# A change to a kernel

A Trainium2 kernel in Tile. Each change is traced through the code before it is run; then its result is given, and at the end why.

## The inputs

From the reference program:

~~~python
kernel_name = 'mk_gnn_ffn_d4_gnn_r16_f70b1a'
~~~

The reference program's inputs, by name, type and shape:

~~~text
x: float32 [3125, 256]
src: int32 [103125]
dst: int32 [103125]
edge_attr_64: float32 [103125, 64]
edge_type_8: int32 [103125]
edge_weight: float32 [103125]
node_type_4: int32 [3125]
L0_gnn_w: float32 [256, 256]
L0_gnn_b: float32 [256]
L0_ffn_sW1: float32 [256, 256]
L0_ffn_sb1: float32 [256]
L0_ffn_sW2: float32 [256, 128]
L0_ffn_sb2: float32 [128]
L0_ffn_sW3: float32 [128, 256]
L0_ffn_sb3: float32 [256]
L0_ffn_eW1: float32 [4, 256, 128]
L0_ffn_eb1: float32 [4, 128]
L0_ffn_eW2: float32 [4, 128, 64]
L0_ffn_eb2: float32 [4, 64]
L0_ffn_eW3: float32 [4, 64, 256]
L0_ffn_eb3: float32 [4, 256]
L0_ffn_gW: float32 [256, 4]
L0_ffn_gb: float32 [4]
L1_gnn_k_linears: float32 [4, 256, 256]
L1_gnn_q_linears: float32 [4, 256, 256]
L1_gnn_v_linears: float32 [4, 256, 256]
L1_gnn_a_linears: float32 [4, 256, 256]
L1_gnn_relation_att: float32 [8, 4, 64, 64]
L1_gnn_relation_msg: float32 [8, 4, 64, 64]
L1_gnn_relation_pri: float32 [8, 4]
L1_gnn_skip: float32 [4]
L1_ffn_gamma: float32 [256]
L1_ffn_beta: float32 [256]
L1_ffn_Wr: float32 [256, 8]
L1_ffn_br: float32 [8]
L1_ffn_W1: float32 [8, 256, 512]
L1_ffn_b1: float32 [8, 512]
L1_ffn_W2: float32 [8, 512, 256]
L1_ffn_b2: float32 [8, 256]
L2_gnn_Wq: float32 [256, 256]
L2_gnn_Wk: float32 [256, 256]
L2_gnn_Wv: float32 [256, 256]
L2_gnn_W1: float32 [64, 256]
L2_gnn_b1: float32 [256]
L2_gnn_W2: float32 [256, 8]
L2_gnn_b2: float32 [8]
L2_gnn_Wo: float32 [256, 256]
L2_gnn_bo: float32 [256]
L2_ffn_Wr: float32 [256, 8]
L2_ffn_br: float32 [8]
L2_ffn_ln_g: float32 [8, 256]
L2_ffn_ln_b: float32 [8, 256]
L2_ffn_W1: float32 [8, 256, 1024]
L2_ffn_b1: float32 [8, 1024]
L2_ffn_W2: float32 [8, 1024, 256]
L2_ffn_b2: float32 [8, 256]
L3_gnn_W: float32 [256, 256]
L3_gnn_a_src: float32 [256]
L3_gnn_a_dst: float32 [256]
L3_gnn_bias: float32 [256]
L3_ffn_Wr: float32 [256, 8]
L3_ffn_br: float32 [8]
L3_ffn_W1: float32 [8, 256, 256]
L3_ffn_b1: float32 [8, 256]
L3_ffn_g1: float32 [8, 256]
L3_ffn_be1: float32 [8, 256]
L3_ffn_m1: float32 [8, 256]
L3_ffn_v1: float32 [8, 256]
L3_ffn_W2: float32 [8, 256, 256]
L3_ffn_b2: float32 [8, 256]
L3_ffn_g2: float32 [8, 256]
L3_ffn_be2: float32 [8, 256]
L3_ffn_m2: float32 [8, 256]
L3_ffn_v2: float32 [8, 256]
L3_ffn_Wo: float32 [8, 256, 256]
L3_ffn_bo: float32 [8, 256]
~~~

## The kernel

This version passes the check below. Parts that the changes do not touch are left out, as marked.

~~~python
from contextlib import ExitStack
import concourse.bass as bass
import concourse.tile as tile
from concourse import mybir
from concourse.masks import make_identity
F = mybir.dt.float32
I32 = mybir.dt.int32
U32 = mybir.dt.uint32
AF = mybir.ActivationFunctionType
OP = mybir.AluOpType
AX = mybir.AxisListType
BF = mybir.dt.bfloat16
PSUM = bass.MemoryType.PSUM
DRAM = bass.MemoryType.DRAM
P = 128
N, NT = 3125, 25
NP = NT * P
E, ET = 103125, 808
EP = ET * P
C = 8
NCH = ET // C
D = 256
GROUPS = [list(range(t, min(t + 4, NT))) for t in range(0, NT, 4)]
SUM_TABLES = 4
SOFTMAX_TABLES = 8
BIG = 1e30
SKIPPED = 1 << 20
CAPS = [
    67, 44, 42, 40, 39, 38, 37, 36, 36, 35, 34, 34, 33, 33, 32, 31, 31, 30, 30, 29, 28, 27, 26, 25, 22,
]
OFFS = [sum(CAPS[:i]) for i in range(NT)]
KS = sum(CAPS)
KMAX = 44
CH = 4
STEP = 2048
BATCHES = [*(range(i, i + 5) for i in range(0, 20, 5)), range(20, 23), range(23, NT)]
# ... lines 37 to 40 left out
class Net:
    def __init__(self, ctx, tc, a, out):
        self.tc, self.nc, self.a, self.out = tc, tc.nc, a, out
        nc = self.nc
        keep = self.keep = ctx.enter_context(tc.tile_pool(name="keep", bufs=1))
        self.x = keep.tile([P, NT, D], F, name="x")
        self.ident = keep.tile([P, P], F, name="ident")
        make_identity(nc, self.ident)
        self.before = keep.tile([P, P], F, name="before")
# ... lines 50 to 59 left out
        self.row_et = keep.tile([P, KS], I32, name="row_et")
        self.row_src = keep.tile([P, KS], I32, name="row_src")
        self.weight = keep.tile([P, KS], F, name="weight")
        dram = ctx.enter_context(tc.tile_pool(name="keep_d", bufs=1, space=DRAM))
# ... lines 64 to 120 left out
    def layernorm(self, pool, src, name, out=None):
# ... lines 122 to 182 left out
    def groups_transposed(self, pool, psum, z, name, scale=None, shift=None):
# ... lines 184 to 220 left out
        nc.vector.tensor_reduce(m, s, axis=AX.X, op=OP.max)
# ... lines 222 to 225 left out
        nc.vector.tensor_reduce(m, s, axis=AX.X, op=OP.add)
        nc.vector.reciprocal(m, m)
        nc.vector.tensor_tensor(s, s, m.unsqueeze(2).to_broadcast([P, nt, n_out]), op=OP.mult)
# ... lines 229 to 231 left out
        at = pool.tile([P, nt, 8], U32, name="top_i")
# ... lines 233 to 253 left out
    def by_places(self, pool, places, w):
        nc, nt, parts = self.nc, w.shape[2], []
        for k in range(2):
# ... lines 257 to 260 left out
            parts.append(h)
        nc.vector.tensor_tensor(parts[0], parts[0], parts[1], op=OP.add)
        return parts[0]
    def top2_weights(self, pool, v):
        return self.by_places(pool, *self.top2(pool, v))
    def gather(self, pool, name, table, index):
        t = pool.tile([P, table.shape[1]], F, name=name)
        self.nc.gpsimd.indirect_dma_start(
            out=t, out_offset=None, in_=table,
            in_offset=bass.IndirectOffsetOnAxis(ap=index, axis=0),
# ... lines 271 to 278 left out
    def repeated(self, pool, rows, col_f, ch):
        nc = self.nc
        cnt = pool.tile([P, C], F, name="rep_cnt")
        for c in range(C):
            scr = pool.tile([P, P], F, name="rep_scr")
            nc.vector.scalar_tensor_tensor(
                scr, rows[:, c * P : (c + 1) * P], col_f[:, ch * C + c : ch * C + c + 1],
                self.before, op0=OP.is_equal, op1=OP.mult, accum_out=cnt[:, c : c + 1],
# ... lines 287 to 291 left out
        rows = self.edge_rows(pool, "dst", ch)
        rep = self.repeated(pool, rows, self.dst_f, ch)
        self.nc.vector.scalar_tensor_tensor(
            self.first_dst[:, cs], rep, float(SKIPPED), self.dst_f[:, cs], op0=OP.mult, op1=OP.add
        )
    def counting(self, pool):
        iota = pool.tile([P, P], F, name="iota")
        self.nc.gpsimd.iota(
            iota, pattern=[[1, P]], base=0, channel_multiplier=0,
# ... lines 301 to 307 stand in the diff
        w_col = sp.tile([P, ET], F, name="deg_w")
        nc.sync.dma_start(w_col, self.a["w_col"])
        part_i = sp.tile([P, 2, ET], I32, name="part_i")
        nc.vector.tensor_scalar(
            part_i[:, 0, :], src_i, 7, None, op0=OP.logical_shift_right
        )
        nc.vector.tensor_scalar(
            part_i[:, 1, :], src_i, P - 1, None, op0=OP.bitwise_and
        )
# ... lines 317 to 328 stand in the diff
            lo = wp.tile([P, C, P], F, name="lo")
            nc.vector.tensor_tensor(
                lo, iota.unsqueeze(1).to_broadcast([P, C, P]),
                part[:, 1, cs].unsqueeze(2).to_broadcast([P, C, P]), op=OP.is_equal,
            )
            nc.vector.tensor_tensor(
                hi, iota[:, :NT].unsqueeze(1).to_broadcast([P, C, NT]),
                part[:, 0, cs].unsqueeze(2).to_broadcast([P, C, NT]), op=OP.is_equal,
            )
            nc.vector.tensor_tensor(
                hi, hi, w_col[:, cs].unsqueeze(2).to_broadcast([P, C, NT]), op=OP.mult
# ... lines 340 to 348 left out
        nc.tensor.transpose(deg_p, deg_t, self.ident[:NT, :NT])
        pos = sp.tile([P, NT], F, name="deg_pos")
        nc.vector.tensor_scalar(pos, deg_p, 0.0, None, op0=OP.is_gt)
        nc.vector.tensor_scalar(dinv, deg_p, 1e-34, None, op0=OP.max)
        nc.scalar.activation(dinv, dinv, AF.Sqrt)
        nc.vector.reciprocal(dinv, dinv)
        nc.vector.tensor_tensor(dinv, dinv, pos, op=OP.mult)
    def gnn0_any(self):
        nc, tc, a = self.nc, self.tc, self.a
        with ExitStack() as ctx:
            self.load_edges(ctx.enter_context(tc.tile_pool(name="g0_edges", bufs=1)))
            pool = ctx.enter_context(tc.tile_pool(name="g0", bufs=1))
            dram = ctx.enter_context(tc.tile_pool(name="g0_dram", bufs=1, space=DRAM))
            table = dram.tile([NP, D], F, name="g0_table")
            sums = [dram.tile([NP + P, D], F, name=f"g0_sum{k}") for k in range(SUM_TABLES)]
            w_col = pool.tile([P, ET], F, name="w_col")
            nc.sync.dma_start(w_col, a["w_col"])
            b_all = self.row_of_all(pool, a["L0_gnn_b"], "g0_b")
            dinv = pool.tile([P, NT], F, name="dinv")
            spare = pool.tile([P, 1], F, name="spare")
            nc.gpsimd.iota(
# ... lines 370 to 398 left out
            with ExitStack() as sub:
                wp = sub.enter_context(tc.tile_pool(name="g0_w", bufs=8))
                psum = sub.enter_context(tc.tile_pool(name="g0_q", bufs=4, space=PSUM))
                for ch in range(NCH):
# ... lines 403 to 412 left out
                    for c in range(C):
                        t = ch * C + c
                        msg = self.gather(wp, "msg", table, self.dst_i[:, t : t + 1])
                        same = wp.tile([P, P], F, name="same")
# ... lines 417 to 424 left out
                        nc.gpsimd.indirect_dma_start(
                            out=sums[t % SUM_TABLES],
                            out_offset=bass.IndirectOffsetOnAxis(ap=to[:, c : c + 1], axis=0),
                            in_=u, in_offset=None, compute_op=OP.add,
                        )
            with ExitStack() as sub:
                wp = sub.enter_context(tc.tile_pool(name="g0_f", bufs=2))
                for g in GROUPS:
                    n = len(g)
                    parts = []
# ... lines 435 to 465 left out
    def edge_softmax(self, heads, q, q_idx, kv, kv_idx, tables, scale=None, more=None):
        nc, tc = self.nc, self.tc
        hd = D // heads
        width = heads * (hd + 1)
        with ExitStack() as sub:
# ... lines 471 to 473 left out
            extra = more(sub) if more else None
            for ch in range(NCH):
                rows = self.edge_rows(wp, "dst", ch)
                add = extra(ch) if extra else None
                for c in range(C):
# ... lines 479 to 481 left out
                    same = wp.tile([P, P], F, name="same")
# ... lines 483 to 497 left out
                    most = wp.tile([P, heads], F, name="most")
# ... lines 499 to 527 left out
                    av = acc[:, :width].rearrange("p (h d) -> p h d", h=heads)
# ... lines 529 to 533 left out
                    nc.gpsimd.indirect_dma_start(
                        out=tables[t % SOFTMAX_TABLES],
                        out_offset=bass.IndirectOffsetOnAxis(
# ... lines 537 to 542 left out
        rows = pool.tile([P, 4, SOFTMAX_TABLES, width], F, name="joined")
# ... lines 544 to 549 left out
    def join_softmax(self, pool, tables, heads, g):
        nc, n, hd = self.nc, len(g), D // heads
        width, kt = heads * (hd + 1), SOFTMAX_TABLES
        rows = self.load_rows(pool, tables, g, width + heads)
        most = pool.tile([P, 4, heads], F, name="j_most")[:, :n, :]
# ... lines 555 to 573 left out
        den = most
        nc.vector.tensor_scalar(den, v[:, :, :, hd], 1e-20, None, op0=OP.max)
        nc.vector.reciprocal(den, den)
        agg = pool.tile([P, 4, D], F, name="j_agg")[:, :n, :]
# ... lines 578 to 731 left out
    def gnn1_any(self):
        nc, tc, a = self.nc, self.tc, self.a
        heads, hd, n_rel = 4, 64, 8
        width = heads * (hd + 1)
        with ExitStack() as ctx:
            pool = ctx.enter_context(tc.tile_pool(name="g1", bufs=1))
            dram = ctx.enter_context(tc.tile_pool(name="g1_dram", bufs=1, space=DRAM))
# ... lines 739 to 896 left out
        wp = ctx.enter_context(tc.tile_pool(name=name + "_hw", bufs=2))
        psum = ctx.enter_context(tc.tile_pool(name=name + "_hp", bufs=2, space=PSUM))
# ... lines 899 to 924 left out
        both = pool.tile([P, NT, 8], F, name="sl_both")
        nc.vector.tensor_tensor(both, places[0], places[1], op=OP.add)
# ... lines 927 to 954 left out
        tiles = pool.tile([P, 8, 1], F, name="sl_t")
# ... lines 956 to 958 left out
        nc.vector.tensor_tensor(base, ends, tiles, op=OP.subtract)
        at = pool.tile([P, NT, 8], F, name="sl_at")
        nc.vector.tensor_tensor(at, upto, total, op=OP.subtract)
# ... lines 962 to 984 left out
        nc.vector.tensor_reduce(number, own, axis=AX.X, op=OP.add)
# ... lines 986 to 995 left out
        rows = pool.tile([P, SLOTS], I32, name="sl_rows")
        nc.vector.tensor_scalar(rows, number, float(P), lane, op0=OP.mult, op1=OP.add)
# ... lines 998 to 1001 left out
        with self.tc.tile_pool(name=name + "_x", bufs=1) as xp:
# ... lines 1003 to 1013 left out
    def chosen_experts(self, ctx, name, hidden, z, scale, shift, logits):
# ... lines 1015 to 1017 left out
        dram = ctx.enter_context(tc.tile_pool(name=name + "_cd", bufs=1, space=DRAM))
        result_d = dram.tile([SLOTS * SLOT, D], F, name="result_d")
        places, w = self.top2(pool, logits)
        with tc.tile_pool(name=name + "_cs", bufs=1, space=PSUM) as psum:
# ... lines 1022 to 1038 left out
        wp = ctx.enter_context(tc.tile_pool(name=name + "_cw", bufs=2))
# ... lines 1040 to 1155 left out
    def gnn2_any(self):
        nc, tc, a = self.nc, self.tc, self.a
        heads, hd = 8, 32
        width = heads * (hd + 1)
        with ExitStack() as ctx:
            pool = ctx.enter_context(tc.tile_pool(name="g2", bufs=1))
            dram = ctx.enter_context(tc.tile_pool(name="g2_dram", bufs=1, space=DRAM))
# ... lines 1163 to 1281 left out
    def gnn3_any(self):
        nc, tc, a = self.nc, self.tc, self.a
        kt = SOFTMAX_TABLES
        with ExitStack() as ctx:
            pool = ctx.enter_context(tc.tile_pool(name="g3", bufs=1))
            dram = ctx.enter_context(tc.tile_pool(name="g3_dram", bufs=1, space=DRAM))
# ... lines 1288 to 1344 left out
                        most = wp.tile([P, 1], F, name="most")
# ... lines 1346 to 1358 left out
                        same = wp.tile([P, P], F, name="same")
# ... lines 1360 to 1478 left out
    def plan(self):
        nc, tc, a = self.nc, self.tc, self.a
        with ExitStack() as ctx:
# ... lines 1482 to 1493 left out
            w_col = pool.tile([P, ET], F, name="w_col")
# ... lines 1495 to 1512 left out
            iota = self.counting(pool)
# ... lines 1514 to 1550 left out
            for t0 in range(0, NT, 5):
# ... lines 1552 to 1561 left out
                for t in range(t0, t0 + 5):
                    at = pool.tile([P, P], I32, name=f"dst_at{t}")
                    nc.gpsimd.indirect_dma_start(
                        out=at, out_offset=None, in_=dst_rows,
                        in_offset=bass.IndirectOffsetOnAxis(ap=tiles_i[:, t : t + 1], axis=0),
# ... lines 1567 to 1590 left out
            top = CAPS[0] + 1
# ... lines 1592 to 1692 left out
            for t0 in range(0, ET, P):
                n, sr = min(P, ET - t0), src_at[:, t0 // P, :]
                both = pool.tile([P, P, 2], F, name="both", bufs=2)
# ... lines 1696 to 1698 left out
                nc.vector.scalar_tensor_tensor(
                    both[:n, :, 0], sr[:n], 8.0, ps[:n, 0], op0=OP.mult, op1=OP.add
                )
                nc.scalar.copy(both[:n, :, 1], ps[:n, 1])
                nc.scalar.dma_start(
                    self.edge_d[t0 * P : (t0 + n) * P].rearrange("(t p) o -> t (p o)", p=P),
                    both[:n].rearrange("t p o -> t (p o)"),
                )
    def edge_scores(self, ctx):
        nc, tc, a, heads = self.nc, self.tc, self.a, 8
        pool = ctx.enter_context(tc.tile_pool(name="sc", bufs=1))
        wp = ctx.enter_context(tc.tile_pool(name="sc_w", bufs=2))
# ... lines 1711 to 1723 left out
        def steps():
            for e0 in range(0, EP, STEP):
                pairs = min(STEP, EP - e0) // 1024
# ... lines 1727 to 1735 left out
                for i in range(pairs):
                    h = wp.tile([P, 2, 2, 512], F, name="eh")
                    for f in range(2):
                        ps = ps_h.tile([P, 2, 512], F, name="ph")
                        for s in range(2):
                            half = slice(s * 64, (s + 1) * 64)
                            self.mm(
# ... lines 1743 to 1750 stand in the diff
                rows = 32 * runs
                for f in range(2):
                    for k in range(runs):
                        nc.tensor.matmul(
                            ps[32 * k : 32 * (k + 1)], w2[:, f, :], hs[k // 2][:, f, k % 2, :],
                            start=f == 0, stop=f == 1,
# ... lines 1757 to 1759 left out
                yield
                ps = ps_s.tile([P, 512], F, name="psc").rearrange("p (c n) -> p c n", c=4)
                for c in range(4):
                    nc.tensor.transpose(
                        ps[:, c, :rows], sc[:rows].rearrange("h (p c) -> h c p", c=4)[:, c, :],
                        self.ident[:rows, :rows],
                    )
                by_edge = wp.tile([P, 4, 4, heads], F, name="by_edge")
                nc.scalar.copy(
# ... lines 1769 to 1777 left out
                yield
        return steps()
    def into_order(self):
        for t in range(NT):
            self.nc.gpsimd.indirect_dma_start(
                out=self.x[:, t, :], out_offset=None, in_=self.x_d,
                in_offset=bass.IndirectOffsetOnAxis(ap=self.order_i[:, t : t + 1], axis=0),
            )
    def out_of_order(self):
        for t in range(NT):
            self.nc.gpsimd.indirect_dma_start(
                out=self.out,
                out_offset=bass.IndirectOffsetOnAxis(ap=self.order_i[:, t : t + 1], axis=0),
                in_=self.x[:, t, :], in_offset=None, bounds_check=N - 1, oob_is_err=False,
            )
    def to_table(self, table, rows, t):
        self.nc.gpsimd.indirect_dma_start(
            out=table,
            out_offset=bass.IndirectOffsetOnAxis(ap=self.order_i[:, t : t + 1], axis=0),
            in_=rows, in_offset=None,
        )
    def masks(self, pool):
        nc = self.nc
        col = pool.tile([P, CAPS[0]], F, name="col_no")
        nc.gpsimd.iota(
            col, pattern=[[1, CAPS[0]]], base=0, channel_multiplier=0,
# ... lines 1804 to 1806 left out
        for t, k in enumerate(CAPS):
            nc.vector.tensor_scalar(
                m[:, OFFS[t] : OFFS[t] + k], col[:, :k], self.count[:, t : t + 1], -BIG,
# ... lines 1810 to 1813 left out
    def parts():
        for t, k in enumerate(CAPS):
            n = -(-k // KMAX)
            size = -(-k // n)
            for i in range(n):
                k0 = i * size
                yield t, k0, min(size, k - k0), i == 0, i == n - 1
    def gnn0_ordered(self):
        nc, tc, a = self.nc, self.tc, self.a
        with ExitStack() as ctx:
            pool = ctx.enter_context(tc.tile_pool(name="o0", bufs=1))
            dram = ctx.enter_context(tc.tile_pool(name="o0_dram", bufs=1, space=DRAM))
            table = dram.tile([NP, D], F, name="o0_table")
# ... lines 1827 to 1830 left out
            dinv = pool.tile([P, NT], F, name="dinv")
            col = pool.tile([P, CAPS[0]], F, name="col_no")
            nc.gpsimd.iota(
                col, pattern=[[1, CAPS[0]]], base=0, channel_multiplier=0,
                allow_small_or_imprecise_dtypes=True,
            )
            row_at = pool.tile([P, 1], F, name="row_at")
            nc.gpsimd.iota(
                row_at, pattern=[[0, 1]], base=0, channel_multiplier=NP,
# ... lines 1840 to 1846 stand in the diff
                    cs = slice(OFFS[t], OFFS[t] + k)
                    got = mp.tile([P, CAPS[0], 2], F, name="got", bufs=5)
                    nc.gpsimd.indirect_dma_start(
                        out=got[:, :k, :].rearrange("p k o -> p (k o)"), out_offset=None,
                        in_=self.edge_d,
                        in_offset=bass.IndirectOffsetOnAxis(
                            ap=self.start_i[:, t : t + 1], axis=0
                        ),
                    )
                    nc.vector.tensor_copy(self.row_et[:, cs], got[:, :k, 0])
                    nc.vector.tensor_copy(self.weight[:, cs], got[:, :k, 1])
                    nc.vector.tensor_scalar(
                        self.row_src[:, cs], self.row_et[:, cs], 3, None,
                        op0=OP.logical_shift_right,
                    )
            def merge(batch):
                for t in batch:
                    k = CAPS[t]
                    cs = slice(OFFS[t], OFFS[t] + k)
# ... lines 1866 to 1869 left out
                    far = mp.tile([P, CAPS[0]], F, name="far", bufs=2)[:, :k]
                    nc.vector.tensor_scalar(
                        far, col[:, :k], count, float(SKIPPED), op0=OP.is_ge, op1=OP.mult
                    )
                    nc.vector.scalar_tensor_tensor(
                        place[:, cs], self.row_src[:, cs], row_at, far, op0=OP.add, op1=OP.add
# ... lines 1876 to 1896 stand in the diff
            def spread(columns):
                for t, k in columns:
                    at = OFFS[t] + k
                    nc.gpsimd.indirect_dma_start(
                        out=dense[t], out_offset=bass.IndirectOffsetOnAxis(
                            ap=place[:, at : at + 1], axis=0
                        ),
                        in_=pair[:, at, :], in_offset=None,
# ... lines 1905 to 1907 left out
            def rows_of(tiles):
                for t in tiles:
                    h_own[t] = self.gather(hp, "h_own", table, self.order_i[:, t : t + 1])
            phases = [*BATCHES[:-2], [*BATCHES[-2], *BATCHES[-1]]]
            h_own = {}
            def in_turn(p):
                if p < len(phases) - 1:
                    return [(t, k) for k in range(CAPS[phases[p][0]]) for t in phases[p] if k < CAPS[t]]
                cols = []
                slow = [(t, k) for k in range(CAPS[BATCHES[-1][0]]) for t in BATCHES[-1] if k < CAPS[t]]
                for k in range(CAPS[BATCHES[-2][0]]):
                    cols += [(t, k) for t in BATCHES[-2] if k < CAPS[t]] + slow[:1]
                    slow = slow[1:]
                return cols + slow
            def prepare(tiles, p):
                merge(tiles)
                if p < len(phases):
                    at, k = OFFS[tiles[-1]], CAPS[tiles[-1]]
# ... lines 1926 to 1939 left out
            iota = self.counting(pool)
            ctx.enter_context(tc.manual_schedule(engines={mybir.EngineType.Pool}))
            with ExitStack() as sub:
# ... lines 1943 to 1951 left out
                with ExitStack() as inner:
# ... lines 1953 to 1956 left out
                    nc.tensor.transpose(ps[:NT, 0, :P], self.type_f, self.ident)
                    type_t = ip.tile([NT, P], F, name="type_t")
                    nc.scalar.copy(type_t, ps[:NT, 0, :P])
                    nc.sync.dma_start(self.type_d.rearrange("(t p) -> t p", p=P), type_t)
                    mv, rs = self.moments(ip, self.x)
                    for g in GROUPS:
# ... lines 1963 to 1966 left out
                        nc.scalar.copy(zt[:, :, :n], ps[:, :, :n])
                        ps = psum.tile([P, 2, 512], F, name="tp")
                        ps = ps.rearrange("p a (b d) -> p (a b) d", d=D)
                        for j, t in enumerate(g):
                            cols = slice(j * P, (j + 1) * P)
# ... lines 1972 to 1978 stand in the diff
                    )
                nc.sync.dma_start(table.rearrange("(t p) d -> p t d", p=P), h)
                rows_of(phases[0])
                prepare(phases[1], 2)
            ap = ctx.enter_context(tc.tile_pool(name="o0_a", bufs=1))
# ... lines 1984 to 1987 left out
            def products(batch):
                first, last = batch is BATCHES[0], batch is BATCHES[-1]
                for fifth in FIFTHS:
                    n0, n = fifth[0] * P, len(fifth) * P
                    rows = []
                    for t in batch:
# ... lines 1994 to 1998 left out
                        rows.append(r)
                        number = np_.tile([P, n], BF, name="number")
                        nc.scalar.copy(number, r[:, :, 1])
# ... lines 2002 to 2004 left out
                    for b in fifth:
# ... lines 2006 to 2008 left out
                        if first:
                            nc.scalar.copy(acc[:, b, :], ps)
                        else:
                            nc.vector.tensor_tensor(acc[:, b, :], acc[:, b, :], ps, op=OP.add)
                        if last:
                            nc.vector.scalar_tensor_tensor(
                                acc[:, b, :], acc[:, b, :], dinv[:, b : b + 1], b_all,
# ... lines 2016 to 2026 left out
            for p in range(len(phases)):
                if p + 1 < len(phases):
                    run(p + 1, in_turn(p + 1))
                if p + 2 < len(phases):
                    prepare(phases[p + 2], p + 3)
                if p < len(phases) - 1:
                    products(BATCHES[p])
                else:
# ... lines 2035 to 2054 stand in the diff
                if t < NT:
                    q = wp.tile([P, D], F, name="q")
                    nc.sync.dma_start(q, q_d[t * P : (t + 1) * P])
                    q_ps = psu.tile([P, D], F, name="q_ps", bufs=2)
# ... lines 2059 to 2068 stand in the diff
                nonlocal held
                t, k0, k, first, final = part
                yield
                agg = wp.tile([P, D], F, name="agg", bufs=3)
                nc.scalar.copy(agg, u[:, 0, :])
                yield
                nc.vector.tensor_tensor(agg, agg, u[:, 1, :], op=OP.add)
                unread.remove(part)
                if not final:
                    held = (agg, most, den)
                    return
                if not first:
                    h_agg, h_most, h_den = held
                    top = wp.tile([P, heads], F, name="top")
                    nc.vector.tensor_tensor(top, most, h_most, op=OP.max)
                    for m, d, g in ((most, den, agg), (h_most, h_den, h_agg)):
                        nc.vector.tensor_tensor(m, m, top, op=OP.subtract)
                        nc.scalar.activation(m, m, AF.Exp)
                        nc.vector.tensor_tensor(d, d, m, op=OP.mult)
                        gv = g.rearrange("p (h d) -> p h d", h=heads)
                        nc.vector.tensor_tensor(
                            gv, gv, m.unsqueeze(2).to_broadcast([P, heads, hd]), op=OP.mult
                        )
                    nc.vector.tensor_tensor(den, den, h_den, op=OP.add)
                    nc.vector.tensor_tensor(agg, agg, h_agg, op=OP.add)
                nc.vector.tensor_scalar(den, den, 1e-20, None, op0=OP.max)
                nc.vector.reciprocal(den, den)
                av = agg.rearrange("p (h d) -> p h d", h=heads)
                nc.vector.tensor_tensor(
                    av, av, den.unsqueeze(2).to_broadcast([P, heads, hd]), op=OP.mult
                )
                yield
                yield from post(t, agg)
            def step_behind():
                while behind:
                    if next(behind[0], behind) is behind:
                        behind.pop(0)
                        continue
                    return
            def sum_up():
                while sums:
                    sums.pop(0)()
            def weighed(part, chunks, e, most):
                t, k0, k, first, final = part
                while unread:
                    sum_up()
                    step_behind()
                unread.append(part)
                den = wp.tile([P, heads], F, name="den", bufs=3)
                nc.vector.tensor_reduce(den, e, axis=AX.X, op=OP.add)
# ... lines 2119 to 2134 stand in the diff
                for _ in range(n):
                    while weigh and next(weigh[0], weigh) is weigh:
                        weigh.pop(0)
            load_q(0)
            for part in self.parts():
                t, k0, k, first, final = part
                q_ps = qs[t]
                s = wp.tile([P, heads, KMAX], F, name="s")
                chunks = []
                pace = 2 if k <= 9 * CH else 3
                for c0 in range(0, k, CH):
                    n = min(CH, k - c0)
                    kv = kvp.tile([P, CH, 2 * D], F, name="kv")
                    for c in range(n):
                        at = OFFS[t] + k0 + c0 + c
                        nc.gpsimd.indirect_dma_start(
                            out=kv[:, c, :], out_offset=None, in_=table,
                            in_offset=bass.IndirectOffsetOnAxis(ap=rows[:, at : at + 1], axis=0),
# ... lines 2153 to 2162 stand in the diff
                        kv[:, :n, :D], kv[:, :n, :D],
                        q_ps.unsqueeze(1).to_broadcast([P, n, D]), op=OP.mult,
                    )
                    nc.vector.tensor_reduce(
                        s[:, :, c0 : c0 + n].rearrange("p h c -> p c h"),
                        kv[:, :n, :D].rearrange("p c (h d) -> p c h d", h=heads),
                        axis=AX.X, op=OP.add,
                    )
                    step_weigh(pace)
                    chunks.append((c0, n, kv))
                while weigh:
                    step_weigh(1)
                sk = s[:, :, :k]
                nc.vector.tensor_tensor(sk, sk, extra(t, k0, k), op=OP.add)
                most = wp.tile([P, heads], F, name="most", bufs=3)
                nc.vector.tensor_reduce(most, sk, axis=AX.X, op=OP.max)
                nc.vector.tensor_scalar(most, most, -0.1 * BIG, None, op0=OP.max)
                nc.vector.tensor_tensor(
                    sk, sk, most.unsqueeze(2).to_broadcast([P, heads, k]), op=OP.subtract
                )
                e = psu.tile([P, 512], F, name="e")[:, : heads * k]
                e = e.rearrange("p (h c) -> p h c", h=heads)
                nc.scalar.activation(e, sk, AF.Exp)
                weigh.append(weighed(part, chunks, e, most))
            while weigh:
# ... lines 2188 to 2190 left out
            while behind:
                step_behind()
    def turned_tile(self, psum, wp, rows):
        ps = psum.tile([P, 2, D], F, name="o").rearrange("p a d -> p (a d)")
        ps = ps[:, :D].rearrange("p (c n) -> p c n", c=2)
        for c in range(2):
            self.nc.tensor.transpose(ps[:, c, :], rows[:, c * P : (c + 1) * P], self.ident)
        sb = wp.tile([P, 2, P], F, name="tt_sb")
        self.nc.scalar.copy(sb, ps)
        return sb
    def gnn1_weights(self, pool):
        nc, tc, a = self.nc, self.tc, self.a
        heads, hd, n_rel = 4, 64, 8
        with ExitStack() as ctx:
            dram = ctx.enter_context(tc.tile_pool(name="o1_att", bufs=1, space=DRAM))
# ... lines 2206 to 2209 left out
            wv = self.typed_weights(pool, a["L1_gnn_v_linears"], "wv")
# ... lines 2211 to 2243 left out
    def gnn1_tables(self, dram):
        nc, tc = self.nc, self.tc
        heads, hd, n_rel = 4, 64, 8
        kv_tab = self.kv_tab = dram.tile([NP * n_rel, 2 * D], F, name="o1_kv")
        kv_nodes = kv_tab.rearrange("(n r) d -> n (r d)", r=n_rel)
        q_d = self.q_d = dram.tile([NP, D], F, name="o1_q")
        with ExitStack() as sub:
# ... lines 2251 to 2255 left out
            wq, wk, wv, msg, att_k = (self.g1[k] for k in ("wq", "wk", "wv", "msg", "att_k"))
            def wide():
                return psum.tile([P, 2, 512], F, name="wide")
            for g in GROUPS:
# ... lines 2260 to 2298 left out
                for j, t in enumerate(g):
                    cols = slice(j * P, (j + 1) * P)
                    kvr = wp.tile([P, n_rel, 2 * D], F, name="kv_rows")
                    for o, w, to in ((kT, att_k, 0), (vT, msg, D)):
                        for c in range(2):
# ... lines 2304 to 2311 left out
                            ps = ps.rearrange("p s (r e) -> p s r e", e=hd)
                            if to:
                                nc.vector.tensor_copy(rows, ps)
                            else:
                                nc.scalar.copy(rows, ps)
                    self.to_table(kv_nodes, kvr.rearrange("p r d -> p (r d)"), t)
                nc.sync.dma_start(
                    q_d[g[0] * P : (g[0] + len(g)) * P].rearrange("(t p) d -> p t d", p=P),
                    q_rows[:, : len(g), :],
                )
    def gnn1_attend(self):
        nc, tc, a = self.nc, self.tc, self.a
        heads = 4
        with ExitStack() as ctx:
# ... lines 2326 to 2330 left out
            for ty in range(4):
                nc.vector.tensor_scalar(
                    gate[:, ty, :], self.type_f, float(ty), skip[:, ty : ty + 1],
                    op0=OP.is_equal, op1=OP.mult,
                )
            with ExitStack() as sub:
# ... lines 2337 to 2341 left out
                    nc.sync.dma_start(
                        wa[:, :, ty, :],
                        a["L1_gnn_a_linears"][ty].rearrange("(c p) m -> p c m", p=P),
                    )
                def extra(t, k0, k):
                    at = OFFS[t] + k0
# ... lines 2348 to 2364 stand in the diff
            at = heads * OFFS[t]
            nc.gpsimd.indirect_dma_start(
                out=self.scores[:, at : at + heads * k], out_offset=None, in_=self.score_d,
                in_offset=bass.IndirectOffsetOnAxis(ap=self.start_i[:, t : t + 1], axis=0),
            )
    def gnn2_ordered(self):
        nc, tc, a = self.nc, self.tc, self.a
        heads, hd = 8, 32
        with ExitStack() as ctx:
            pool = ctx.enter_context(tc.tile_pool(name="o2", bufs=1))
            dram = ctx.enter_context(tc.tile_pool(name="o2_dram", bufs=1, space=DRAM))
            kv_tab = dram.tile([NP, 2 * D], F, name="o2_kv")
            q_d = dram.tile([NP, D], F, name="o2_q")
            with ExitStack() as sub:
# ... lines 2379 to 2382 left out
                for t, k in enumerate(CAPS):
                    v = self.scores[:, heads * OFFS[t] : heads * (OFFS[t] + k)]
                    v = v.rearrange("p (k h) -> p k h", h=heads)
                    nc.vector.tensor_tensor(
                        v, v,
                        mask[:, OFFS[t] : OFFS[t] + k].unsqueeze(2).to_broadcast([P, k, heads]),
# ... lines 2389 to 2398 left out
                for g, zt in zip(GROUPS, zT):
                    n = len(g)
                    q_rows = wp.tile([P, 4, D], F, name="q_rows")
                    for j, t in enumerate(g):
# ... lines 2403 to 2405 left out
                        nc.scalar.activation(q_rows[:, j, :], ps, AF.Copy, scale=hd**-0.5)
                        kv = wp.tile([P, 2 * D], F, name="kv_rows", bufs=3)
                        ps = psum.tile([P, 2 * D], F, name="hkv")
                        self.mm(ps, [(zt[:, c, cols], wkv[:, c, :, :]) for c in range(2)])
                        nc.scalar.copy(kv, ps)
                        self.to_table(kv_tab, kv, t)
                    nc.sync.dma_start(
                        q_d[g[0] * P : (g[0] + n) * P].rearrange("(t p) d -> p t d", p=P),
                        q_rows[:, :n, :],
                    )
            with ExitStack() as sub:
# ... lines 2417 to 2421 left out
                def extra(t, k0, k):
                    v = self.scores[:, heads * OFFS[t] : heads * (OFFS[t] + CAPS[t])]
                    return v.rearrange("p (k h) -> p h k", h=heads)[:, :, k0 : k0 + k]
                def post(t, agg):
                    at = self.turned_tile(psum, wp, agg)
                    yield
                    po = psum.tile([P, 2, D], F, name="o")[:, 0, :]
                    self.mm(
                        po, [(self.ones, bo)] + [(at[:, c, :], wo[:, c, :]) for c in range(2)]
# ... lines 2431 to 2437 stand in the diff
            pool = ctx.enter_context(tc.tile_pool(name="o3", bufs=1))
            dram = ctx.enter_context(tc.tile_pool(name="o3_dram", bufs=1, space=DRAM))
            h_tab = dram.tile([NP, D + 1], F, name="o3_h")
            own_d = dram.tile([NP, D], F, name="o3_own")
            zd = dram.tile([NP, D], F, name="o3_z")
# ... lines 2443 to 2447 left out
            with ExitStack() as sub:
# ... lines 2449 to 2457 left out
                for g, zt in zip(GROUPS, zT):
                    for j, t in enumerate(g):
# ... lines 2460 to 2464 left out
                        nc.scalar.copy(hs[:, :D], ps)
# ... lines 2466 to 2475 left out
                nc.tensor.transpose(ps, hs_all[:, :, D], self.ident)
# ... lines 2477 to 2490 left out
            psu = ctx.enter_context(tc.tile_pool(name="o3_u", bufs=2, space=PSUM))
            late = []
            for t in range(NT):
# ... lines 2494 to 2502 left out
                most = wp.tile([P, 5], F, name="most")
# ... lines 2504 to 2506 left out
                m, b1, b5, p_own, den = (most[:, i : i + 1] for i in range(5))
# ... lines 2508 to 2540 left out
                def sums(t=t, u=u, zt=zt, h_own=h_own, den=den, p_own=p_own):
# ... lines 2542 to 2547 left out
                    nc.vector.scalar_tensor_tensor(
                        acc, acc, den, bias, op0=OP.mult, op1=OP.add
# ... lines 2550 to 2558 left out
    def store(self):
# ... lines 2560 to 2562 left out
        with tc.If(ordered > 0) as cmp:
            with tc.tile_pool(name="o1_dram", bufs=1, space=DRAM) as dram:
# ... lines 2565 to 2572 left out
            with tc.tile_pool(name="scores", bufs=1) as sp:
                self.scores = sp.tile([P, 8 * KS], F, name="scores")
# ... lines 2575 to 2589 left out
                with tc.tile_pool(name="first", bufs=2) as fp:
# ... lines 2591 to 2605 left out
def laid_out(inputs):
# ... lines 2607 to 2612 left out
    src, dst = edges(a.pop("src"), NP - 1), edges(a.pop("dst"), NP - 1)
# ... lines 2614 to 2661 left out
~~~

## The check

Each version is built for the chip and then run in the instruction-level simulator with its race detector on. The run must end, and the outputs must be finite and agree with the reference within bounds. A version can fail by a data race, a semaphore race, a deadlock, NaN or inf, wrong values, a read of memory that it has not written, or a refusal by the build. The simulator fills memory that was never written with NaN and refuses most reads of bytes that still belong to an earlier tile. Tile gives a tile its slot at its first write; tiles of one tag take their slots in the order in which the code first writes them, while other ready work may be reordered; a deadlock over slots is found when the kernel is built.

## Change 1, to the kernel above

~~~diff
--- before.py
+++ after.py
@@ -301,7 +301,7 @@
             allow_small_or_imprecise_dtypes=True,
         )
         return iota
-    def degrees(self, sp, psum, dinv, wp, iota, apart=False):
+    def degrees(self, sp, psum, dinv, wp, iota):
         nc = self.nc
         src_i = sp.tile([P, ET], I32, name="deg_src")
         nc.sync.dma_start(src_i, self.a["src_col"])
@@ -317,12 +317,6 @@
         part = sp.tile([P, 2, ET], F, name="part")
         nc.vector.tensor_copy(part, part_i)
         deg_ps = psum.tile([NT, P], F, name="deg", bufs=1)
-        if apart:
-            count_ps = psum.tile([P, P], F, name="deg_i", bufs=1)
-            nc.scalar.copy(count_ps, iota)
-            w_ps = psum.tile([P, ET], F, name="deg_w", bufs=1)
-            nc.scalar.copy(w_ps, w_col)
-            iota, w_col = count_ps, w_ps
         for ch in range(NCH):
             cs = slice(ch * C, (ch + 1) * C)
             hi = wp.tile([P, C, NT], F, name="hi")
@@ -1743,8 +1737,6 @@
                                 ps[:, s, :], [(w1[half, f * P : (f + 1) * P], ef[half, i, :])]
                             )
                         nc.scalar.activation(h[:, f], ps, AF.Relu, bias=b1[:, f, :])
-                        if f == 0:
-                            yield
                     hs.append(h)
                     yield
                 ps = ps_s.tile([P, 512], F, name="psc")
@@ -1840,7 +1832,6 @@
                 allow_small_or_imprecise_dtypes=True,
             )
             mp = ctx.enter_context(tc.tile_pool(name="o0_m", bufs=1))
-            pm = ctx.enter_context(tc.tile_pool(name="o0_pm", bufs=1, space=PSUM))
             def fetch(batch):
                 for t in batch:
                     k = CAPS[t]
@@ -1876,21 +1867,18 @@
                     )
                     src = mp.tile([P, CAPS[0]], F, name="src_k", bufs=2)[:, :k]
                     nc.vector.tensor_tensor(src, self.row_src[:, cs], far, op=OP.add)
-                    both = pm.tile([P, 2, CAPS[0]], F, name="both")[:, :, :k]
-                    nc.scalar.copy(both[:, 0, :], src)
-                    nc.scalar.copy(both[:, 1, :], w)
                     for i0 in range(0, k, CAPS[0] // 2 + 1):
                         n = min(CAPS[0] // 2 + 1, k - i0)
                         eq = mp.tile([P, (CAPS[0] // 2 + 1) * CAPS[0]], F, name="eq")[:, : n * k]
                         eq = eq.rearrange("p (i j) -> p i j", j=k)
                         nc.vector.tensor_tensor(
                             eq, src[:, i0 : i0 + n].unsqueeze(2).to_broadcast([P, n, k]),
-                            both[:, 0, :].unsqueeze(1).to_broadcast([P, n, k]), op=OP.is_equal,
+                            src.unsqueeze(1).to_broadcast([P, n, k]), op=OP.is_equal,
                         )
                         to = pair[:, OFFS[t] + i0 : OFFS[t] + i0 + n, :]
                         nc.vector.tensor_reduce(to[:, :, 1], eq, axis=AX.X, op=OP.add)
                         nc.vector.tensor_tensor(
-                            eq, eq, both[:, 1, :].unsqueeze(1).to_broadcast([P, n, k]), op=OP.mult
+                            eq, eq, w.unsqueeze(1).to_broadcast([P, n, k]), op=OP.mult
                         )
                         nc.vector.tensor_reduce(to[:, :, 0], eq, axis=AX.X, op=OP.add)
             idle = pool.tile([P, 64], F, name="idle")
@@ -1972,7 +1960,7 @@
                             self.mm(ps[:, j, :], [(zt[:, c, cols], w[:, c, :]) for c in range(2)])
                         nc.scalar.copy(h[:, g[0] : g[0] + len(g), :], ps[:, : len(g), :])
                 psum = sub.enter_context(tc.tile_pool(name="o0_p", bufs=1, space=PSUM))
-                self.degrees(sp, psum, dinv, wp, iota, True)
+                self.degrees(sp, psum, dinv, wp, iota)
                 for t in range(NT):
                     nc.vector.tensor_scalar(
                         h[:, t, :], h[:, t, :], dinv[:, t : t + 1], None, op0=OP.mult
@@ -2035,20 +2023,114 @@
                     products(BATCHES[-2])
                     products(BATCHES[-1])
             self.clear_slots()
-    def attend(self, heads, q_d, table, rows, extra, post, beside=iter(()), n_beside=0):
+    def attend(self, heads, q_d, table, rows, extra, post, beside=iter(())):
+        nc, tc = self.nc, self.tc
+        hd = D // heads
+        with ExitStack() as sub:
+            kvp = sub.enter_context(tc.tile_pool(name="at_kv", bufs=11))
+            vp = sub.enter_context(tc.tile_pool(name="at_v", bufs=6))
+            wp = sub.enter_context(tc.tile_pool(name="at_w", bufs=2))
+            psu = sub.enter_context(tc.tile_pool(name="at_u", bufs=1, space=PSUM))
+            held = None
+            for t, k0, k, first, final in self.parts():
+                if first:
+                    q = wp.tile([P, D], F, name="q")
+                    nc.sync.dma_start(q, q_d[t * P : (t + 1) * P])
+                    q_ps = psu.tile([P, D], F, name="q_ps", bufs=2)
+                    nc.scalar.copy(q_ps, q)
+                s = wp.tile([P, heads, KMAX], F, name="s")
+                chunks = []
+                for c0 in range(0, k, CH):
+                    n = min(CH, k - c0)
+                    kv = kvp.tile([P, CH, 2 * D], F, name="kv")
+                    for c in range(n):
+                        at = OFFS[t] + k0 + c0 + c
+                        nc.gpsimd.indirect_dma_start(
+                            out=kv[:, c, :], out_offset=None, in_=table,
+                            in_offset=bass.IndirectOffsetOnAxis(ap=rows[:, at : at + 1], axis=0),
+                        )
+                    next(beside, None)
+                    nc.vector.tensor_tensor(
+                        kv[:, :n, :D], kv[:, :n, :D],
+                        q_ps.unsqueeze(1).to_broadcast([P, n, D]), op=OP.mult,
+                    )
+                    nc.vector.tensor_reduce(
+                        s[:, :, c0 : c0 + n].rearrange("p h c -> p c h"),
+                        kv[:, :n, :D].rearrange("p c (h d) -> p c h d", h=heads),
+                        axis=AX.X, op=OP.add,
+                    )
+                    chunks.append((c0, n, kv))
+                sk = s[:, :, :k]
+                nc.vector.tensor_tensor(sk, sk, extra(t, k0, k), op=OP.add)
+                most = wp.tile([P, heads], F, name="most")
+                nc.vector.tensor_reduce(most, sk, axis=AX.X, op=OP.max)
+                nc.vector.tensor_scalar(most, most, -0.1 * BIG, None, op0=OP.max)
+                nc.vector.tensor_tensor(
+                    sk, sk, most.unsqueeze(2).to_broadcast([P, heads, k]), op=OP.subtract
+                )
+                e = psu.tile([P, 512], F, name="e")[:, : heads * k]
+                e = e.rearrange("p (h c) -> p h c", h=heads)
+                nc.scalar.activation(e, sk, AF.Exp)
+                den = wp.tile([P, heads], F, name="den")
+                nc.vector.tensor_reduce(den, e, axis=AX.X, op=OP.add)
+                u = psu.tile([P, 2, D], F, name="u")
+                for c0, n, kv in chunks:
+                    v = kv[:, :n, D:].rearrange("p c (h d) -> p c h d", h=heads)
+                    wv = vp.tile([P, CH, D], F, name="wv")
+                    nc.vector.tensor_tensor(
+                        wv[:, :n, :].rearrange("p c (h d) -> p c h d", h=heads), v,
+                        e[:, :, c0 : c0 + n].rearrange("p h c -> p c h").unsqueeze(3).to_broadcast(
+                            [P, n, heads, hd]
+                        ),
+                        op=OP.mult,
+                    )
+                    if n % 2:
+                        nc.vector.memset(wv[:, n, :], 0.0)
+                    for c in range(0, n, 2):
+                        nc.tensor.matmul(
+                            u, self.ident, wv[:, c : c + 2, :],
+                            start=c0 == 0 and c == 0, stop=c0 + c + 2 >= k,
+                        )
+                agg = wp.tile([P, D], F, name="agg")
+                nc.scalar.copy(agg, u[:, 0, :])
+                nc.vector.tensor_tensor(agg, agg, u[:, 1, :], op=OP.add)
+                if not final:
+                    held = (agg, most, den)
+                    continue
+                av = agg.rearrange("p (h d) -> p h d", h=heads)
+                if not first:
+                    h_agg, h_most, h_den = held
+                    top = wp.tile([P, heads], F, name="top")
+                    nc.vector.tensor_tensor(top, most, h_most, op=OP.max)
+                    for m, d, g in ((most, den, agg), (h_most, h_den, h_agg)):
+                        nc.vector.tensor_tensor(m, m, top, op=OP.subtract)
+                        nc.scalar.activation(m, m, AF.Exp)
+                        nc.vector.tensor_tensor(d, d, m, op=OP.mult)
+                        gv = g.rearrange("p (h d) -> p h d", h=heads)
+                        nc.vector.tensor_tensor(
+                            gv, gv, m.unsqueeze(2).to_broadcast([P, heads, hd]), op=OP.mult
+                        )
+                    nc.vector.tensor_tensor(den, den, h_den, op=OP.add)
+                    nc.vector.tensor_tensor(agg, agg, h_agg, op=OP.add)
+                nc.vector.tensor_scalar(den, den, 1e-20, None, op0=OP.max)
+                nc.vector.reciprocal(den, den)
+                nc.vector.tensor_tensor(
+                    av, av, den.unsqueeze(2).to_broadcast([P, heads, hd]), op=OP.mult
+                )
+                post(t, agg)
+    def attend_in_order(self, heads, q_d, table, rows, extra, post):
         nc, tc = self.nc, self.tc
         hd = D // heads
         E = mybir.EngineType
         with ExitStack() as sub:
-            kvp = sub.enter_context(tc.tile_pool(name="at_kv", bufs=13))
+            kvp = sub.enter_context(tc.tile_pool(name="at_kv", bufs=11))
+            vp = sub.enter_context(tc.tile_pool(name="at_v", bufs=6))
             wp = sub.enter_context(tc.tile_pool(name="at_w", bufs=2))
             psu = sub.enter_context(tc.tile_pool(name="at_u", bufs=1, space=PSUM))
             sub.enter_context(
                 tc.manual_schedule(engines={E.Pool, E.DVE, E.PE, E.Activation})
             )
             weigh, sums, behind, unread = [], [], [], []
-            n_chunks = sum(-(-k // CH) for _, _, k, _, _ in self.parts())
-            at_chunk = given = 0
             held = None
             qs = {}
             def load_q(t):
@@ -2059,10 +2141,10 @@
                     nc.scalar.copy(q_ps, q)
                     qs[t] = q_ps
             def add_up(chunks, u, k):
-                for c0, n, kv in chunks:
+                for c0, n, wv in chunks:
                     for c in range(0, n, 2):
                         nc.tensor.matmul(
-                            u, self.ident, kv[:, c : c + 2, D:],
+                            u, self.ident, wv[:, c : c + 2, :],
                             start=c0 == 0 and c == 0, stop=c0 + c + 2 >= k,
                         )
             def finish(part, u, most, den):
@@ -2119,16 +2201,17 @@
                 u = psu.tile([P, 2, D], F, name="u")
                 for c0, n, kv in chunks:
                     v = kv[:, :n, D:].rearrange("p c (h d) -> p c h d", h=heads)
+                    wv = vp.tile([P, CH, D], F, name="wv")
                     nc.vector.tensor_tensor(
-                        v, v,
+                        wv[:, :n, :].rearrange("p c (h d) -> p c h d", h=heads), v,
                         e[:, :, c0 : c0 + n].rearrange("p h c -> p c h").unsqueeze(3).to_broadcast(
                             [P, n, heads, hd]
                         ),
                         op=OP.mult,
                     )
                     if n % 2:
-                        nc.vector.memset(kv[:, n, D:], 0.0)
-                    sums.append(lambda c=(c0, n, kv): add_up([c], u, k))
+                        nc.vector.memset(wv[:, n, :], 0.0)
+                    sums.append(lambda c=(c0, n, wv): add_up([c], u, k))
                     yield
                 behind.append(finish(part, u, most, den))
             def step_weigh(n):
@@ -2153,10 +2236,6 @@
                         )
                     step_behind()
                     sum_up()
-                    at_chunk += 1
-                    while given * n_chunks < at_chunk * n_beside:
-                        given += 1
-                        next(beside, None)
                     if c0 == CH and final:
                         load_q(t + 1)
                     nc.vector.tensor_tensor(
@@ -2348,17 +2427,15 @@
                     return mask[:, at : at + k].unsqueeze(1).to_broadcast([P, heads, k])
                 def post(t, agg):
                     at = self.turned_tile(psum, wp, agg)
-                    yield
                     for ty in range(0, 4, 2):
                         po = psum.tile([P, 2, D], F, name="o")
                         self.mm(po, [(at[:, c, :], wa[:, c, ty : ty + 2, :]) for c in range(2)])
-                        yield
                         for i in range(2):
                             self.add_weighted(t, po[:, i, :], gate[:, ty + i, t : t + 1])
-                self.attend(
-                    heads, self.q_d, self.kv_tab, self.row_et, extra, post,
-                    self.edge_scores(sub), 2 * EP // 1024 + 2 * -(-EP // STEP),
-                )
+                scores = self.edge_scores(sub)
+                self.attend(heads, self.q_d, self.kv_tab, self.row_et, extra, post, scores)
+                for _ in scores:
+                    pass
     def scores_by_node(self):
         nc, heads = self.nc, 8
         for t, k in enumerate(CAPS):
@@ -2431,7 +2508,7 @@
                     )
                     yield
                     nc.vector.tensor_tensor(self.x[:, t, :], self.x[:, t, :], po, op=OP.add)
-                self.attend(heads, q_d, kv_tab, self.row_src, extra, post)
+                self.attend_in_order(heads, q_d, kv_tab, self.row_src, extra, post)
     def gnn3_ordered(self):
         nc, tc, a = self.nc, self.tc, self.a
         with ExitStack() as ctx:
~~~

### Trace

1. Hunks in order.
- H1, H2, H6: `degrees` loses `apart` and the PSUM copies `deg_i`, `deg_w`; `iota` and `w_col` are read from SBUF.
- H3: `edge_scores` loses the `yield` after `f == 0`.
- H4, H5: PSUM pool `o0_pm` and tile `both` go; `merge` reads `src` and `w` from SBUF.
- H7: a new `attend` without `manual_schedule`: `at_kv` bufs=11, `at_v` bufs=6 (tag `wv`), `at_w` bufs=2, PSUM `q_ps`, `e`, `u`. The old body becomes `attend_in_order`, kv 13 to 11, plus `at_v`.
- H8, H9: `add_up` and `weighed` use `wv` instead of `kv[..., D:]`.
- H10: the `beside` pacing leaves the in-order loop.
- H11: gnn1 `post` is no longer a generator; `scores` is drained after `attend`.
- H12: gnn2 calls `attend_in_order`.

2. H1, H2, H6. Are the operands written and legal? `iota` is written by `gpsimd.iota` in `counting`, `w_col` by `nc.sync.dma_start(w_col, ...)`. Both span partitions 0 to 127, so the two SBUF inputs of each `tensor_tensor` start in quadrant 0. The default `apart=False` already described this path. Three PSUM banks fewer.

3. H5. `src` is written by the `tensor_tensor` just above; `w` is defined in lines 1866 to 1869, left out, and was already read by `nc.scalar.copy(both[:, 1, :], w)` at the same point. Both copies were fp32 into fp32, so values are equal if `w` is unchanged. The waits that go are ScalarE's on `src` and `w` and VectorE's on `both`; the read of `src` is now a same-engine read after write, tracked by Tile on the tile. Closed.

4. Part sizes. t=0: 67 gives n=2, size 34, parts (0, 34) and (34, 33), 9 chunks each. t=1: k=44, 11 chunks. t=2: k=42, 11 chunks, last n=2. t=24: k=22, 6 chunks.

5. New `attend`, tag `kv`. All chunks of a part stay live until the `wv` products, which need `e`, which needs every chunk. The peak is 11 at t=1 and t=2; bufs=11 fits exactly. The next part's first gather waits for the release of chunk 0, whose last reader is `tensor_tensor(wv..., v, e...)`. That needs a `wv` slot, freed by matmuls into `u`, which need only the previous `agg` copy and add. None of these needs a later `kv`. Bytes: 11 × 8 KiB + 6 × 4 KiB = 112 KiB against 104 KiB; the total cannot be formed, and growth is 8 KiB.

6. Tags in `at_w`, bufs=2. Part (0,0) takes `most`, `den`, `agg` slot A and holds them; part (0,34) takes slot B and reads both. Part t=1 writes the third `most` after the merge releases one of the two slots. The merge depends only on part (0,34). Only t=0 is split, so two slots are enough. `q_ps` is set when `first` and carried to (0,34).

7. `u` and odd chunks. `u` is 2 × 256 fp32, one bank. `start` is set at c0=0, c=0 only. For k=33 the last chunk has c0=32, n=1: `memset(wv[:, 1, :], 0.0)`, the matmul reads `wv[:, 0:2]`, stop as 34 >= 33. For k=39, n=3: column 3 is zeroed, reads 0:2 and 2:4. For k=42, n=2: column 2 and 3 are not read. Every column read is written. The product has one PSUM input (`e`), as the Trainium skill, "PSUM — Partial Sum Buffer", demands. `e` takes 4 × 44 = 176 of 512 columns.

8. H3, H10, H11: is the generator finished? EP/STEP = 50.5, so 51 rounds; yields fall from 304 to 101 + 102 = 203. Chunks number 18 + 11+11+10+10+10+10+9+9+9+9+9+9+9+8+8+8+8+8+8+7+7+7+7+6 = 225 > 203. The drain loop does nothing more, and the pools on `sub` are open throughout. `post(t, agg)` has no `yield` left, so the direct call executes it.

9. `attend_in_order`, tag `kv` with 11 slots under a fixed engine order. The gathers of chunk j are issued before `step_weigh(pace)` of chunk j, but on Pool. On VectorE the `kv` × `q_ps` product of chunk j follows 'j × pace' steps of the previous part, and each step frees one old `kv` (its last reader is now the `wv` product). With m old chunks, chunk j needs m + j + 1 − 11 frees. m=9, next 9 (pace 2): j=2 needs 1, has 4. m=9, next t=1 (pace 3): j=10 needs 9, has 9.

10. m=11 (t=1), next t=2, j=0: needs 11 + 1 − 11 = 1 free, has 0. All 11 slots hold t=1 chunks when the first t=2 gather is written. The VectorE code order is then:
- `step_behind(); sum_up()`, which touch part (0,34), not t=1's `kv`;
- `tensor_tensor(kv[:, :n, :D], kv[:, :n, :D], q_ps...)` on the new chunk, which needs the gather;
- `step_weigh(pace)`, which holds the first `wv` product that would release t=1 chunk 0.
`weigh.append(weighed(...))` only creates the generator; nothing of it runs before that `step_weigh`. So the gather waits for a slot, the slot waits for the `wv` product, and the product stands behind the multiply that waits for the gather.

11. Does reordering break the cycle? `manual_schedule(engines={E.Pool, E.DVE, E.PE, E.Activation})` covers VectorE, and the function name and the interleaving generators treat it as code order. The VectorE queue is strict FIFO. Check against the passing constant: with 13 slots, m=11, j=0 needs 0 frees; j=1 needs 0; j=2 needs 1, and the `sum_up()` at j=1 has released three. 13 agrees with the need for at least 12 slots at j=0. Moving the product into `wv` frees `kv` one step earlier but not before chunk 0 of the next part. The same shortage recurs from t=2 (11 chunks) to t=3.

12. Tag `wv` in order, 6 slots. At most `pace` = 3 are written between two `sum_up()` calls in the loop. The `while weigh` drain leaves little: (0,34) 9 chunks are consumed within t=1's 33 steps. The final drain, for t=24, has 6 chunks, equal to bufs; lines 2188 to 2190 are left out. No shortage here.

13. Weighing. H1 to H6 and the new `attend` close, subject to SBUF space, which cannot be summed; an overflow of space in gnn1 or gnn2 would be a refusal, possible but not shown. The cycle of step 10 is certain on every schedule that keeps VectorE in code order: 11 live `kv` tiles, a twelfth needed before any release. It is traced in the `tc.If(ordered > 0)` branch and should be found when the kernel is built. The forecast is a deadlock over `at_kv` slots in `attend_in_order` at the step from t=1 to t=2.

Verdict before the run: it deadlocks (chance of passing: 7 in 100).

### Result

The version deadlocked.

~~~text
DeadlockException: Deadlock detected!
Tile kv_21666 (needed by I-21669, InstDMACopy from kernel.py::2233) is waiting for a slot of tag 'kv' (without tag= or offset=, a tile's tag is its name) of pool 'at_kv' (bufs=11); all of that tag's slots are held by kv_21422, kv_21446, kv_21477, kv_21505, kv_21525, kv_21540, kv_21557, kv_21588, kv_21608, kv_21627, kv_21643.
Tile q_22385 (needed by I-22386, InstDMACopy from kernel.py::2139) is waiting for a slot of tag 'q' (without tag= or offset=, a tile's tag is its name) of pool 'at_w' (bufs=2); all of that tag's slots are held by q_21943, q_22167.
If the tiles on a line above must be live at the same time, raise bufs= for their tag or give some of them another tag.
  line 2726, in kernel: with tile.TileContext(nc) as tc, ExitStack() as ctx:
~~~

## Trying a fix

Step 10 found this fault: `kv_21666`, gathered at line 2233 in `attend_in_order`, waits behind eleven `at_kv` holders, the chunks of t=1. The `q_22385` line follows from that stall. A repair must supply a twelfth slot; thirteen would cost 8 KiB more.

~~~diff
--- before.py
+++ after.py
@@ -2124,5 +2124,5 @@
         E = mybir.EngineType
         with ExitStack() as sub:
-            kvp = sub.enter_context(tc.tile_pool(name="at_kv", bufs=11))
+            kvp = sub.enter_context(tc.tile_pool(name="at_kv", bufs=12))
             vp = sub.enter_context(tc.tile_pool(name="at_v", bufs=6))
             wp = sub.enter_context(tc.tile_pool(name="at_w", bufs=2))
~~~

With 12 slots and 11 old chunks, chunk j of the next part needs j frees before its gathers, and pace 3 has issued up to 3j products. Smaller parts need fewer. `wv` has at most three unsummed tiles in the loop and one in the last drain. The two pools take 96 + 24 = 120 KiB in gnn2, 16 KiB more than before the change; whether that fits beside `scores` is the main risk, and it looks likely. Chance of passing: 82 in 100.

The patched version passed the check.

The run confirms that twelve slots end the deadlock and that 120 KiB fits in gnn2; nothing was run on a chip. The patch cures the fault for the check and gives up one slot of the cut from 13 to 11. "A repair must supply a twelfth slot" is too strong: by count, moving `step_weigh(pace)` ahead of the `q_ps` multiply would also free a slot in time, though no run tested it.

## Why change 1 failed

Rule, from the message and the code: a tag needs as many slots as tiles live at once in the fixed engine order. `weighed` first advances at `step_weigh(pace)` in chunk 0 of the next part, behind that chunk's multiply. The passing kernel had the same order, protected by 13 slots. With 12, at pace 2 (k ≤ 36), the previous part has at most 10 chunks, and chunk j needs at most j − 1 frees against 2j.

On a chip. The build stops while the instructions are being ordered, so no program exists and nothing reaches a chip.

The trace in hindsight. Step 10 decided it. Step 12 stands: in the loop at most `pace` = 3 `wv` tiles are written between two `sum_up()` calls, and each part's products end within the next part's steps. Step 10 is false in one detail: at chunk 0 of t=2, `step_behind(); sum_up()` no longer touch part (0,34), whose sums and `finish` ended inside the chunk loop of t=1; both lists are empty there, and the cycle is unchanged. Step 11 took `manual_schedule` to keep VectorE in code order; the deadlock agrees with that. Steps 3 and 12 rested on left-out lines, and steps 5 and 13 left SBUF space open; the pass of the patched version settles these for the check.

To carry over. When a pool's `bufs` is cut in a loop whose engine order is fixed and whose releases are deferred into the next iteration, count the largest set of held tiles plus those the next iteration writes before the first releasing instruction in that engine's order, and repeat the count at each later write against the releases that stand ahead of it.
